# A change to a kernel

A Trainium2 kernel in raw Bass. Each change is traced through the code before it is run; then its result is given, and at the end why.

## The inputs

The reference program's inputs, by name, type and shape:

~~~text
L0_attn_hidden_states: float32 [8, 512, 512]
L0_attn_w_q: float32 [512, 512]
L0_attn_w_kv: float32 [64, 512]
L0_attn_w_proj: float32 [512, 512]
L0_attn_b_proj: float32 [512]
L0_ffn_gate_w: float32 [32, 512]
L0_ffn_gate_bias: float32 [32]
L0_ffn_fc1_w: float32 [256, 512]
L0_ffn_fc2_w: float32 [512, 256]
L0_ffn_w1: float32 [32, 256, 256]
L0_ffn_w2: float32 [32, 256, 256]
L0_ffn_shared_up_w: float32 [1024, 512]
L0_ffn_shared_down_w: float32 [512, 1024]
~~~

## The kernel

This version passes the check below. Parts that the changes do not touch are left out, as marked.

~~~python
import numpy as np
import concourse.bass as bass
from concourse import mybir
from contextlib import ExitStack
F32 = mybir.dt.float32
F32R = mybir.dt.float32r
U32 = mybir.dt.uint32
I32 = mybir.dt.int32
ALU = mybir.AluOpType
ACT = mybir.ActivationFunctionType
AX = mybir.AxisListType
P = 128
B, S, D = 8, 512, 512
T = B * S
TB = S // P
G = T // P
KC = D // P
NH, HD = 16, 32
LAT, INTER, E = 256, 256, 32
# ... lines 20 to 23 left out
ROUTED_SCALE = 2.5
EPS = 1e-5
FG = LAT + E
# ... lines 27 to 29 left out
ROW = LAT + E + 1
# ... lines 31 to 34 left out
COL, _at = {}, 0
for _n, _w in WIDTHS.items():
    COL[_n] = slice(_at, _at + _w)
    _at += _w
NCONST = _at
def at(i, per, n):
    return i * per + (BASE + n)
def three(pe, out, lhs, rhs, first, last):
    (lh, ll), (rh, rl) = lhs, rhs
    pe.matmul(out, ll, rh, start=first, stop=False)
    pe.matmul(out, lh, rl, start=False, stop=False)
    return pe.matmul(out, lh, rh, start=False, stop=last)
def pipeline(eng, stages, turns, per):
# ... lines 48 to 53 left out
            for lag, step in stages:
                step(i, s - lag)
    for s in range(max(lag for lag, _ in stages)):
# ... lines 57 to 63 stand in the diff
        def sem(name):
            return ctx.enter_context(nc.semaphore(name))
        R = 2
        ident = cst[:, COL["ident"]]
        wst = sb("f_wst", [P, KC, FG])
        whi = sb("f_whi", [P, KC, FG], F32R)
        wlo = sb("f_wlo", [P, KC, FG], F32R)
        xt = [sb(f"f_xt{u}", [P, TB, D]) for u in range(R)]
        xn = sb("f_xn", [P, TB, D])
        hi = [sb(f"f_hi{u}", [P, KC, S], F32R) for u in range(R)]
        lo = [sb(f"f_lo{u}", [P, KC, S], F32R) for u in range(R)]
# ... lines 75 to 81 left out
        pt = [ctx.enter_context(nc.psum_tensor(f"f_pt{c}", [P, S], F32)) for c in range(KC)]
        pf = [ctx.enter_context(nc.psum_tensor(f"f_pf{i}", [P, S], F32)) for i in range(TB)]
# ... lines 84 to 101 left out
        def first(i):
            return isinstance(i, int) and i == 0
        @block.sync
        def _(sp):
            for s_ in xnt_saved:
                sp.sem_inc(s_, 16 * BASE)
# ... lines 108 to 112 left out
            def store_halves(i, u):
                sp.wait_ge(lo_made, after(i, u, KC, KC))
# ... lines 115 to 122 left out
        def _(act):
            for s_ in (hi_made, half_made, xl_made):
                act.sem_inc(s_, BASE)
            for s_ in xl_saved:
                act.sem_inc(s_, 16 * BASE)
            act.dma_start(wst[:, :, :], fc1g).then_inc(w_in, 16)
            act.dma_start(ident, consts[:, COL["ident"]]).then_inc(ident_in, 16)
            act.dma_start(cst[:, P:NCONST], consts[:, P:NCONST]).then_inc(cst_in, 16)
            act.wait_ge(w_in, 16)
            nc.scalar.activation(whi[:, :, :], wst[:, :, :], ACT.Copy).then_inc(whi_made, 1)
# ... lines 133 to 135 left out
            def high(i, u):
                act.wait_ge(xnt_done, after(i, u, TB, TB))
                if not first(i):
                    act.wait_ge(xnt_saved[u % R], stored(i, u - R))
                act.wait_ge(fc_done, after(i, u - R, TB, TB))
                for c in range(KC):
                    nc.scalar.activation(hi[u % R][:, c, :], pt[c][:, :], ACT.Copy).then_inc(hi_made, 1)
            def latent(i, u):
                if not first(i):
                    act.wait_ge(xl_saved[u % R], xl_stored(i, u - R))
                act.wait_ge(lg_made, after(i, u - R, TB, TB))
                for t in range(TB):
# ... lines 148 to 154 stand in the diff
        @block.tensor
        def _(pe):
            pe.sem_inc(xnt_done, BASE)
            pe.sem_inc(fc_done, BASE)
            pe.wait_ge(ident_in, 16)
            def turn(i, u):
                pe.wait_ge(lo_made, after(i, u, KC, 0))
                for t in range(TB):
                    pe.wait_ge(xn_made, after(i, u, TB, t + 1))
                    for c in range(KC):
                        mm = pe.transpose(pt[c][:, t * P:(t + 1) * P], xn[:, t, c * P:(c + 1) * P], ident)
                    mm.then_inc(xnt_done, 1)
            def multiply(i, u):
                if first(i) and u == 0:
                    pe.wait_ge(wlo_made, 1)
                pe.wait_ge(lo_made, after(i, u, KC, KC))
                for t in range(TB):
                    pe.wait_ge(xl_made, after(i, u - 1, TB, t + 1))
                    for c in range(KC):
                        tok = slice(t * P, (t + 1) * P)
                        mm = three(pe, pf[t][:, 0:FG], (hi[u % R][:, c, tok], lo[u % R][:, c, tok]),
                                   (whi[:, c, :], wlo[:, c, :]), c == 0, c == KC - 1)
                    mm.then_inc(fc_done, 1)
            pipeline(pe, ((1, turn), (2, multiply)), B // R, R)
        @block.vector
        def _(dve):
            for s_ in (veps_made, xn_made, lo_made, lg_made, chain):
                dve.sem_inc(s_, BASE)
            NC = 3 * TB
            def statistics(i, u):
# ... lines 185 to 189 left out
                dve.sem_inc(passed, 1)
# ... lines 191 to 210 left out
            def low(i, u):
                dve.wait_ge(fc_done, after(i, u - R, TB, TB))
                if not first(i):
                    dve.wait_ge(xnt_saved[u % R], stored(i, u - R))
                for c in range(KC):
                    dve.wait_ge(hi_made, after(i, u, KC, c + 1))
                    nc.vector.tensor_tensor(lo[u % R][:, c, :], pt[c][:, :], hi[u % R][:, c, :].bitcast(F32),
                                            ALU.subtract).then_inc(lo_made, 1)
            def copy_logits(i, u):
                for t in range(TB):
                    dve.wait_ge(xl_made, after(i, u, TB, t + 1))
                    nc.vector.tensor_copy(logits[:, bass.ds(i * R * TB + (u * TB + t), 1), :],
                                          xl[u % R][:, t:t + 1, LAT:FG]).then_inc(lg_made, 1)
# ... lines 224 to 230 stand in the diff
        def sem(name):
            return ctx.enter_context(nc.semaphore(name))
        R, W = 4, 2048
        pieces = []
        for dram, hi, lo in halves:
            for a in range(0, hi.shape[1], W):
# ... lines 237 to 242 stand in the diff
        equal = sb("r_equal", [P, G, E])
        other = sb("r_other", [P, G, E])
# ... lines 245 to 256 left out
        before = [sb(f"r_before{i}", [P, G, E]) for i in range(2)]
# ... lines 258 to 266 left out
        pt = [ctx.enter_context(nc.psum_tensor(f"r_pt{c}", [P, S], F32)) for c in range(4)]
        landed = [sem(f"r_landed{r}") for r in range(R)]
        hi_made, lo_made, proj_in = sem("r_hi_made"), sem("r_lo_made"), sem("r_proj_in")
# ... lines 270 to 275 stand in the diff
        def _(sp):
            sp.dma_start(bia[:, :], bias.partition_broadcast(P)).then_inc(b_in, 16)
            for to, src in ((xh, xnt_hi), (xlo, xnt_lo)):
# ... lines 279 to 281 left out
                    sp.wait_ge(lo_made, k - R + 1)
                sp.dma_start(stage[:, k % R, 0:n], dram).then_inc(landed[k % R], 16)
# ... lines 284 to 292 stand in the diff
        @block.gpsimd
        def _(pool):
            nc.gpsimd.memset(empty[:, :], 0.0).then_inc(empty_made, 1)
            pool.wait_ge(empty_made, 1)
            nc.gpsimd.tensor_copy(empty[:, ROW - 1:ROW].bitcast(U32), cst[:, COL["spare"]]).then_inc(empty_made, 1)
# ... lines 298 to 303 stand in the diff
            pool.wait_ge(tail_sent, 16)
        @block.scalar
        def _(act):
            nc.scalar.activation(score[:, :, :], logits[:, :, :], ACT.Exp, scale=-1.0).then_inc(exp_made, 1)
            act.wait_ge(ones_made, 1)
            nc.scalar.activation(ones_r[:, :], ones[:, :], ACT.Copy).then_inc(rounded, 1)
            nc.scalar.activation(tri_r[:, :], cst[:, COL["tri"]], ACT.Copy).then_inc(rounded, 1)
            for k, (dram, hi, lo, n) in enumerate(pieces):
                act.wait_ge(landed[k % R], 16 * (k // R + 1))
                nc.scalar.activation(hi, stage[:, k % R, 0:n], ACT.Copy).then_inc(hi_made, 1)
        @block.tensor
        def _(pe):
            pe.wait_ge(picked_made, 1)
            pe.wait_ge(rounded, 2)
            for h in range(2):
                half_g = slice(h * G // 2, (h + 1) * G // 2)
                pe.matmul(pt[h][:, :], tri_r[:, :], picked_r[:, half_g, :], start=True, stop=True)
                pe.matmul(pt[2 + h][:, :], ones_r[:, :], picked_r[:, half_g, :], start=True, stop=True).then_inc(counted, 1)
        @block.vector
        def _(dve):
            linked = [0]
            def link(ins):
                linked[0] += 1
                ins.then_inc(chain, 1)
                dve.wait_ge(chain, linked[0])
# ... lines 329 to 362 left out
            link(nc.vector.tensor_tensor(grouped(biased), grouped(biased),
                                         per_group(twice_g).unsqueeze(2).broadcast_to([P, G * NG, GE]), ALU.add))
            for g in range(G):
                last = nc.vector.max(top8[:, g, :], biased[:, g, :])
            link(last)
            for g in range(G):
                last = nc.vector.match_replace(out=other[:, g, :], in_to_replace=top8[:, g, :],
                                               in_values=biased[:, g, :], imm_value=BIG)
            link(last)
            link(nc.vector.tensor_tensor(picked_r[:, :, :], other[:, :, :], biased[:, :, :], ALU.not_equal))
            dve.sem_inc(picked_made, 1)
# ... lines 374 to 382 stand in the diff
                n = G // 2 - h
                link(nc.vector.tensor_copy(before[0][:, h * G // 2 + 1:h * G // 2 + 1 + n, :],
                                           pt[2 + h][:, 0:n * E].rearrange("p (g e) -> p g e", e=E)))
# ... lines 386 to 392 left out
            link(nc.vector.tensor_tensor(count[:, :], earlier_tiles[:, G - 1, :], pt[3][:, (G // 2 - 1) * E:G // 2 * E], ALU.add))
# ... lines 394 to 414 left out
            for g in range(G):
                last = nc.vector.max(top8[:, g, :], other[:, g, :])
# ... lines 417 to 432 left out
HC = NH // KC
SHALF = S // 2
ROWS = [3, 2, 1, 0]
SPC = [0, 128, 384, 768]
NSP = 10 * P
PTC = {0: (0, 0), 1: (512, 128), 3: (896, 384), 2: (1024, 256)}
def q_slot(n):
    return (n - 1) * HC
Q_AT = {q_slot(n): n for n in range(1, KC)}
# ... lines 442 to 446 left out
U_ORDER += ["q0", "kv", "vt"]
QK_AT = {"q1": 0, "q2": 1, "q3": 2, "q0": 3, "kv": 4}
# ... lines 449 to 455 stand in the diff
        def sem(name):
            return ctx.enter_context(nc.semaphore(name))
        def pb(name):
            return ctx.enter_context(nc.psum_tensor(name, [P, S], F32))
        ident = cst[:, COL["ident"]]
        mask = cst[:, COL["mask"]]
        tables = {"q": (cst[:, COL["cosq"]], cst[:, COL["sinq"]]), "k": (cst[:, COL["cosk"]], cst[:, COL["sink"]])}
        (wq_hi, wq_lo), (wkv_hi, wkv_lo), (up_hi, up_lo), (down_hi, down_lo) = [
            [w.rearrange("p (c n) -> p c n", c=c) for w in pair]
            for pair, c in ((wq, KC), (wkv, KC), (wup, KC), (wdown, SC))]
        kv = sb("m_kv", [P, S])
        q = sb("m_q", [P, S])
        rot = sb("m_rot", [P, S])
        qhi = sb("m_qhi", [P, S], F32R)
# ... lines 470 to 481 stand in the diff
        sqhi = sb("m_sqhi", [P, 2, SHALF], F32R)
        sqlo = sb("m_sqlo", [P, 2, SHALF], F32R)
        res = sb("m_res", [P, TB, D])
        bp = sb("m_bp", [P, D])
        row = [sb(f"m_row{u}", [P, ROW]) for u in range(2)]
        idx = [sb(f"m_idx{u}", [P, TOPK], U32) for u in range(2)]
        pidx = sb("m_pidx", [P, E // (G // 2)], U32)
        psS = [pb(f"m_psS{i}") for i in range(2)]
        psT = [pb(f"m_psT{i}") for i in range(2)]
        psO, psU = pb("m_psO"), pb("m_psU")
        psY = [pb(f"m_psY{i}") for i in range(2)]
        dve_passed, pool_passed, sp_passed = sem("m_dve_passed"), sem("m_pool_passed"), sem("m_sp_passed")
        u_done, s_done, t_done, pv_done = sem("m_u_done"), sem("m_s_done"), sem("m_t_done"), sem("m_pv_done")
        y_step, y_done = sem("m_y_step"), sem("m_y_done")
        qk_copied, hi_made = sem("m_qk_copied"), sem("m_hi_made")
        exp_done, relu_made, sqhi_made = sem("m_exp_done"), sem("m_relu_made"), sem("m_sqhi_made")
        ta_out, tb_out, o_out = sem("m_ta_out"), sem("m_tb_out"), sem("m_o_out")
# ... lines 499 to 505 stand in the diff
        row_in = [sem(f"m_row_in{u}") for u in range(2)]
        idx_made = [sem(f"m_idx_made{u}") for u in range(2)]
# ... lines 508 to 511 left out
        block = ctx.enter_context(nc.Block())
# ... lines 513 to 515 left out
        def before(b, c):
            return (b, c - 1) if c else (b - 1, KC - 1)
        @block.sync
        def _(sp):
            def load_tokens(b, h):
                tok = slice(h * SHALF, (h + 1) * SHALF)
                for to, src, landed in ((xh, xnt_hi, xh_in), (xlo, xnt_lo, xlo_in)):
                    sp.dma_start(to[:, :, tok].bitcast(F32),
                                 src[bass.ds(b, 1)].rearrange("a p c s -> (a p) c s")[:, :, tok]).then_inc(landed, 16)
            def stack(b, c, turn):
                sp.wait_ge(hi_made, at(turn, NQK, QK_AT[f"q{c}"] + 1))
                sp.sem_inc(sp_passed, 1)
                sp.wait_ge(s_done, at(b, NH * TB, HC * TB * (c - 1)))
                def move(j, k, src):
                    sp.dma_start(qs[k * HD:(k + 1) * HD, c % 2, j, :].bitcast(F32),
                                 src[j * HD:(j + 1) * HD, :].bitcast(F32)).then_inc(qs_in[c % 2][j], 16)
# ... lines 532 to 537 left out
            for j in range(HC):
                sp.sem_inc(qs_in[0][j], 16 * BASE - NQ)
                sp.sem_inc(qs_in[1][j], 16 * BASE)
            sp.dma_start(bp[:, :], bproj.partition_broadcast(P)).then_inc(bp_in, 16)
# ... lines 542 to 557 left out
        def _(pool):
            for a in sums:
                pool.dma_start(a[T:T + SPARE, :], empty[:, 0:LAT]).then_inc(zeroed, 16)
            with pool.Fori(0, G // 2) as i:
                def pace(n):
                    pool.wait_ge(exp_done, at(i, PACE, 2 * n))
                    pool.sem_inc(pool_passed, 1)
                def fill(j):
                    pool.indirect_dma_start(out=xs, out_offset=bass.IndirectOffsetOnAxis(ap=pidx[:, j:j + 1], axis=0),
                                            in_=empty[:, :], in_offset=None, bounds_check=SLOTS - 1,
                                            oob_is_err=False).then_inc(pads_sent, 16)
                for a in sums:
# ... lines 570 to 586 stand in the diff
                        pool.indirect_dma_start(out=xs, out_offset=bass.IndirectOffsetOnAxis(ap=idx[u][:, k:k + 1], axis=0),
                                                in_=row[u][:, :], in_offset=None).then_inc(sent[u], 16)
                    pool.wait_ge(pidx_made, i + 1)
                    pool.sem_inc(pool_passed, 1)
# ... lines 591 to 594 left out
                pool.sem_inc(pool_passed, 1)
            pool.wait_ge(zeroed, 16 * len(sums) * (1 + G // 2))
        @block.scalar
        def _(act):
            for s_ in (exp_done, relu_made, sqhi_made, ta_out, tb_out, o_out):
                act.sem_inc(s_, BASE)
            act.sem_inc(qk_copied, BASE - 2)
            act.sem_inc(hi_made, BASE - 2)
            act.sem_inc(saved, 16 * BASE)
            def copy_out(b, name):
                act.wait_ge(u_done, at(b, NU, U_AT[name] + 1))
                if name == "kv":
                    act.wait_ge(v_made, at(b, 1, 0))
# ... lines 608 to 610 left out
                nc.scalar.activation((kv if name == "kv" else q)[:, :], psU[:, :], ACT.Copy).then_inc(qk_copied, 1)
            def high(b, name):
                act.wait_ge(rotated, at(b, NQK, QK_AT[name] + 1))
                if name == "kv":
                    act.wait_ge(s_done, at(b, NH * TB, NH * TB))
                    nc.scalar.activation(ks[:, :], kv[0:96, :], ACT.Copy).then_inc(hi_made, 1)
                else:
# ... lines 618 to 621 left out
                    nc.scalar.activation(qhi[:, :], q[:, :], ACT.Copy).then_inc(hi_made, 1)
# ... lines 623 to 626 left out
            with act.Fori(0, B) as b:
                def exps(h, i):
# ... lines 629 to 631 left out
                        act.wait_ge(inv_made, at(b, NH, h - 1))
                    cols = sc[:, h % 2, SPC[i]:SPC[i] + (i + 1) * P]
                    nc.scalar.activation(cols, cols, ACT.Exp, bias=low[:, h % 2, i:i + 1], scale=-1.0,
# ... lines 635 to 648 stand in the diff
                    act.wait_ge(sqhi_made, at(b, NH, s))
                    nc.scalar.activation(relu[:, :], psU[:, 0:SHALF], ACT.Relu).then_inc(relu_made, 1)
# ... lines 651 to 653 left out
                for s in range(NSLOT):
# ... lines 655 to 660 left out
                        tb(t)
                    if s < NH:
# ... lines 663 to 668 stand in the diff
                        ta(t, 2)
                    if s in Q_AT:
# ... lines 671 to 680 stand in the diff
                act.wait_ge(y_out, at(b, 8, 8))
                act.dma_start(partial[bass.ds(b * S, S), :].rearrange("(i p) d -> p i d", p=P),
# ... lines 683 to 685 left out
        def _(dve):
            dve.sem_inc(rot_step, BASE - 2 * 3)
            dve.sem_inc(rotated, BASE - 2)
            dve.sem_inc(lo_made, BASE - 2)
# ... lines 690 to 697 stand in the diff
                r_ = rot[0:96, :] if name == "kv" else rot[:, :]
                cos, sin = (a[0:96, :] if name == "kv" else a for a in tables["k" if name == "kv" else "q"])
                if 0 in parts:
                    dve.wait_ge(qk_copied, at(b, NQK, n + 1))
                    dve.wait_ge(rotated, at(b, NQK, n))
                    dve.sem_inc(dve_passed, 1)
                    nc.vector.stream_shuffle(r_, x_, [(i + HD // 2) % HD for i in range(HD)]).then_inc(rot_step, 1)
# ... lines 705 to 710 left out
            def low_part(b, name):
                dve.wait_ge(hi_made, at(b, NQK, QK_AT[name] + 1))
                dve.wait_ge(rotated, at(b, NQK, QK_AT[name] + 1))
                if name == "kv":
                    nc.vector.tensor_tensor(ks[HD:2 * HD, :], kv[HD:2 * HD, :], ks[HD:2 * HD, :].bitcast(F32),
                                            ALU.subtract).then_inc(lo_made, 1)
                else:
                    c = int(name[1:])
                    bb, cc = before(b if c else b + 1, c)
                    for j in range(HC):
                        dve.wait_ge(qs_in[cc % 2][j], stacked(bb, cc))
# ... lines 722 to 729 stand in the diff
                rotate(-1, name)
            for name in ("q0", "kv"):
                low_part(-1, name)
            place_values(-1)
            with dve.Fori(0, B) as b:
                def mask_and_min(h, i):
# ... lines 736 to 742 left out
                    dve.sem_inc(dve_passed, 1)
# ... lines 744 to 746 left out
                def scale(h):
# ... lines 748 to 750 left out
                    for i in range(TB):
                        cols = sc[:, h % 2, SPC[i]:SPC[i] + (i + 1) * P]
                        last = nc.vector.tensor_scalar(cols, cols, inv[:, h % 2, i:i + 1], None, ALU.mult)
                    last.then_inc(scaled, 1)
# ... lines 755 to 763 left out
                def add_result(k, i):
                    dve.wait_ge(y_done, at(b, 8, 2 * k + i + 1))
# ... lines 766 to 803 left out
        @block.tensor
        def _(pe):
# ... lines 806 to 812 stand in the diff
                if last.startswith("up"):
                    pe.wait_ge(relu_made, at(b, NH, int(last[2:]) + 1))
                elif last == "vt":
                    pe.wait_ge(v_made, at(b, 1, 1 - back))
                else:
                    pe.wait_ge(qk_copied, at(b, NQK, QK_AT[last] + 1))
            def project(b, name, whi, wlo):
# ... lines 820 to 823 left out
                for c in range(KC):
                    mm = three(pe, psU[:, :], (whi[:, c, :], wlo[:, c, :]), (xh[:, c, :], xlo[:, c, :]),
                               c == 0, c == KC - 1)
                mm.then_inc(u_done, 1)
# ... lines 828 to 830 left out
            def turn_values(b):
                bank_free(b, "vt")
                pe.wait_ge(rotated, at(b, NQK, QK_AT["kv"] + 1))
                for i in range(TB):
                    mm = pe.transpose(psU[:, i * P:(i + 1) * P], kv[:, i * P:(i + 1) * P], ident)
                mm.then_inc(u_done, 1)
# ... lines 837 to 839 left out
            with pe.Fori(0, B) as b:
                def up(s):
# ... lines 842 to 844 left out
                    for c in range(KC):
                        mm = three(pe, psU[:, 0:SHALF], (up_hi[:, c, cols], up_lo[:, c, cols]),
                                   (xh[:, c, tok], xlo[:, c, tok]), c == 0, c == KC - 1)
                    mm.then_inc(u_done, 1)
                def down(s):
# ... lines 850 to 853 left out
                    for i in range(2):
                        tok = slice(i * P, (i + 1) * P)
                        mm = three(pe, psY[i][:, :], (sqhi[:, s % 2, tok], sqlo[:, s % 2, tok]),
                                   (down_hi[:, s % 8, :], down_lo[:, s % 8, :]), s % 8 == 0, s % 8 == 7)
                    mm.then_inc(y_step, 1)
                    if s % 8 == 7:
                        pe.wait_ge(y_step, at(b, NH, s + 1))
                        pe.sem_inc(y_done, 2)
                def scores(h, i):
                    k = h * TB + ROWS.index(i)
                    c = h // HC
                    if i == ROWS[0]:
                        pe.wait_ge(qs_in[c % 2][h % HC], stacked(b, c))
# ... lines 867 to 873 left out
                def transposes(h, g):
                    if g == 0:
                        pe.wait_ge(scaled, at(b, NH, h + 1))
                        pe.wait_ge(ta_out, at(b, 2 * NH, 2 * h))
                        todo = [(0, 0, i) for i in range(4)]
                    elif g == 1:
                        pe.wait_ge(tb_out, at(b, NH, h))
                        todo = [(1, 1, i) for i in range(1, 4)] + [(1, 3, 3)]
                    else:
                        pe.wait_ge(ta_out, at(b, 2 * NH, 2 * h + 1))
                        todo = [(0, 2, i) for i in range(2, 4)]
                    for bank, j, i in todo:
                        first, query = PTC[j]
# ... lines 887 to 909 stand in the diff
                    pe.wait_ge(y_out, at(b, 8, 2 * (k + 1) + i + 1))
                    tok = slice((2 * k + i) * P, (2 * k + i + 1) * P)
                    for c in range(KC):
                        mm = pe.matmul(psY[i][:, :], ot[:, c, tok], wproj[:, c, :], start=(c == 0), stop=(c == KC - 1))
                    mm.then_inc(y_done, 1)
                for s in range(NSLOT):
# ... lines 916 to 928 left out
                        transposes(t, 1)
                    if s < NH:
# ... lines 931 to 944 stand in the diff
                attention_result(0, 1)
                turn_values(b)
                attention_result(1, 0)
                attention_result(1, 1)
NR = 16
NY = 4
WR = 2
def experts(nc, w1, w2, cst, experts_dram, xs, sums):
    with ExitStack() as ctx:
        def sb(name, shape, dt=F32):
            return ctx.enter_context(nc.sbuf_tensor(name, shape, dt))
        def sem(name):
            return ctx.enter_context(nc.semaphore(name))
        def pb(name):
            return ctx.enter_context(nc.psum_tensor(name, [P, S], F32))
# ... lines 960 to 964 left out
        row = [sb(f"e_row{u}", [P, ROW]) for u in range(NR)]
# ... lines 966 to 969 left out
        psX, psH, psT, psY = ([pb(f"e_ps{n}{u}") for u in range(2)] for n in "XHTY")
# ... lines 971 to 974 left out
        row_in = [sem(f"e_row_in{u}") for u in range(NR)]
        x_turned, h_done, h_turned, y_done = sem("e_x_turned"), sem("e_h_done"), sem("e_h_turned"), sem("e_y_done")
# ... lines 977 to 983 left out
        def first(i, u, n):
            return isinstance(i, int) and i * NR + u < n
        @block.sync
        def _(sp):
            sp.dma_start(table[:, :], experts_dram.rearrange("(a n) -> a n", a=1)).then_inc(table_in, 16)
# ... lines 989 to 1047 left out
        def _(pe):
# ... lines 1049 to 1051 left out
            def turn_x(i, u):
                pe.wait_ge(row_in[u], i * 16 + 16)
                for c in range(LC):
                    mm = pe.transpose(psX[u % 2][:, c * P:(c + 1) * P], row[u % NR][:, c * P:(c + 1) * P], ident)
# ... lines 1056 to 1059 left out
            def product(i, u, w, out, lhs, done):
                e = expert[u % NR]
                for c in range(LC):
                    mm = pe.matmul(out[u % 2][:, 0:INTER], lhs[u % 2][:, c * P:(c + 1) * P],
# ... lines 1064 to 1069 left out
            def turn_h(i, u):
                pe.wait_ge(relu_made, num(i, u, 1))
                for c in range(IC):
                    mm = pe.transpose(psT[u % 2][:, c * P:(c + 1) * P], relu[u % 2][:, c * P:(c + 1) * P], ident)
# ... lines 1074 to 1080 left out
def combine(nc, fc2, cst, sums, partial, out):
    R = 8
    with ExitStack() as ctx:
        def sb(name, shape, dt=F32):
            return ctx.enter_context(nc.sbuf_tensor(name, shape, dt))
        def sem(name):
            return ctx.enter_context(nc.semaphore(name))
# ... lines 1088 to 1093 left out
        psT, psO = ([ctx.enter_context(nc.psum_tensor(f"c_ps{n}{u}", [P, S], F32)) for u in range(2)] for n in "TO")
# ... lines 1095 to 1099 left out
        def _(sp):
            for s_ in saved:
                sp.sem_inc(s_, 16 * BASE)
            with sp.Fori(0, G // R) as i:
                for u in range(R):
                    rows = bass.ds(i * R * P + u * P, P)
# ... lines 1106 to 1138 left out
        def _(pe):
            pe.sem_inc(turned, BASE)
            pe.sem_inc(done, BASE)
            def turn(i, u):
                pe.wait_ge(y_made, at(i, R, u + 1))
                pe.wait_ge(yt_made, at(i, R, u - 1))
                for c in range(LC):
                    mm = pe.transpose(psT[u % 2][:, c * P:(c + 1) * P], y[u % 2][:, c * P:(c + 1) * P], ident)
                mm.then_inc(turned, 1)
            def multiply(i, u):
# ... lines 1149 to 1152 left out
                for c in range(LC):
                    mm = pe.matmul(psO[u % 2][:, :], yt[u % 2][:, c * P:(c + 1) * P], w[:, c, :],
                                   start=(c == 0), stop=(c == LC - 1))
                mm.then_inc(done, 1)
            pipeline(pe, ((0, turn), (1, multiply)), G // R, R)
def constant_table():
# ... lines 1159 to 1168 left out
    base = ((np.arange(0, HD, 2, dtype=f) + f(0.4 * HD)) / f(1.4 * HD)).astype(f)
    xs = (base[None] ** ((t - S // 2) / f(128))[:, None]).astype(f)
    d = p % HD
    cos, sin, xs = (np.asarray(a[:, d % (HD // 2)].T, np.float64) for a in (np.cos(freqs.astype(np.float64)), np.sin(freqs.astype(np.float64)), xs))
    sign = np.where(d < HD // 2, -1.0, 1.0)[:, None]
    w = float(f(HD ** -0.5))
    c[:, COL["cosq"]], c[:, COL["sinq"]] = -w * cos * xs, -w * sign * sin * xs
    c[:, COL["cosk"]], c[:, COL["sink"]] = w * cos / xs, w * sign * sin / xs
    c[:, COL["token"]] = np.arange(G)[None] * P + p[:, None]
    c[:, COL["earlier"]] = np.tril(np.ones((NG, NG)), -1).reshape(1, -1)
    c[:, COL["tile"]] = np.arange(3)[None] + 3 * p[:, None]
    c[:, COL["lane"]] = p[:, None]
    c[:, COL["spare"]] = T + p[:, None]
    return c
# ... lines 1183 to 1189 stand in the diff
    partial = nc.dram_tensor("partial", (T, D), F32, kind="Internal").ap()
    with ExitStack() as ctx:
        cst = ctx.enter_context(nc.sbuf_tensor("cst", [P, NCONST], F32))
# ... lines 1193 to 1214 stand in the diff
    return np.ascontiguousarray(w.reshape(chunks, P, -1).transpose(1, 0, 2).reshape(P, -1))
def per_expert(w):
    w = w.transpose(0, 2, 1).reshape(E, LC, P, -1)
    return np.ascontiguousarray(w.transpose(2, 0, 1, 3).reshape(P, -1))
def kernel(L0_attn_hidden_states, L0_attn_w_q, L0_attn_w_kv, L0_attn_w_proj, L0_attn_b_proj, L0_ffn_gate_w,
# ... lines 1220 to 1226 left out
    arrays = {
        "x": np.ascontiguousarray(a(L0_attn_hidden_states).reshape(T, D)),
# ... lines 1229 to 1247 left out
~~~

## The check

Each version is built for the chip and then run in the instruction-level simulator with its race detector on. The run must end, and the outputs must be finite and agree with the reference within bounds. A version can fail by a data race, a semaphore race, a deadlock, NaN or inf, wrong values, a read of memory that it has not written, or a refusal by the build. The simulator fills memory that was never written with NaN and refuses most reads of bytes that still belong to an earlier tile.

## Change 1, to the kernel above

~~~diff
--- before.py
+++ after.py
@@ -57,7 +57,7 @@
         for lag, step in stages:
             if s < lag:
                 step(turns, s - lag)
-def front(nc, x, consts, fc1g, xnt_hi, xnt_lo, xlat, cst, logits):
+def front(nc, x, consts, fc1g, xnt_hi, xnt_lo, rows, cst, logits):
     with ExitStack() as ctx:
         def sb(name, shape, dt=F32):
             return ctx.enter_context(nc.sbuf_tensor(name, shape, dt))
@@ -148,7 +148,7 @@
                     act.wait_ge(fc_done, after(i, u, TB, t + 1))
                     nc.scalar.activation(xl[u % R][:, t, :], pf[t][:, 0:FG], ACT.Copy).then_inc(xl_made, 1)
                 act.wait_ge(xl_made, after(i, u, TB, TB))
-                act.dma_start(xlat[bass.ds(i * R * S + u * S, S), :].rearrange("(i p) l -> p i l", p=P),
+                act.dma_start(rows[bass.ds(i * R * S + u * S, S), 0:LAT].rearrange("(i p) l -> p i l", p=P),
                               xl[u % R][:, :, 0:LAT]).then_inc(xl_saved[u % R], 16)
             pipeline(act, ((0, root), (1, high), (2, latent)), B // R, R)
             act.wait_ge(cst_in, 16)
@@ -224,7 +224,7 @@
             dve.wait_ge(whi_made, 1)
             nc.vector.tensor_tensor(wlo[:, :, :], wst[:, :, :], whi[:, :, :].bitcast(F32), ALU.subtract).then_inc(wlo_made, 1)
             pipeline(dve, ((0, statistics), (1, low), (0, normalise), (2, copy_logits)), B // R, R)
-def routing(nc, xnt_hi, xnt_lo, xh, xlo, bias, cst, logits, weights_sb, slots_sb, pads_sb, empty, xs, experts_dram, halves, proj_in_sb, wproj):
+def routing(nc, xnt_hi, xnt_lo, xh, xlo, bias, cst, logits, rows, slots_sb, pads_sb, empty, xs, experts_dram, halves, proj_in_sb, wproj):
     with ExitStack() as ctx:
         def sb(name, shape, dt=F32):
             return ctx.enter_context(nc.sbuf_tensor(name, shape, dt))
@@ -237,6 +237,7 @@
                 z = min(hi.shape[1], a + W)
                 pieces.append((dram[:, a:z], hi[:, a:z], lo[:, a:z], z - a))
         stage = sb("r_stage", [P, R, W])
+        tagged = sb("r_tagged", [P, G, ROW - LAT])
         bia = sb("r_bias", [P, E])
         score = sb("r_score", [P, G, E])
         biased = sb("r_biased", [P, G, E])
@@ -270,6 +271,7 @@
         chain, b_in, exp_made, picked_made = sem("r_dve_chain"), sem("r_b_in"), sem("r_exp_made"), sem("r_picked_made")
         counted, ones_made, rounded, x_in = sem("r_counted"), sem("r_ones_made"), sem("r_rounded"), sem("r_x_in")
         empty_made, tail_sent = sem("r_empty_made"), sem("r_tail_sent")
+        weighed, tagged_saved, named = sem("r_weighed"), sem("r_tagged_saved"), sem("r_named")
         expert_made, expert_saved, copied = sem("r_expert_made"), sem("r_expert_saved"), sem("r_copied")
         block = ctx.enter_context(nc.Block())
         @block.sync
@@ -284,9 +286,13 @@
             sp.dma_start(proj_in_sb, wproj).then_inc(proj_in, 16)
             for halves_of in (xnt_hi, xnt_lo):
                 sp.dma_start(halves_of[B], halves_of[0]).then_inc(copied, 16)
+            sp.wait_ge(named, 1)
+            sp.wait_ge(weighed, 1)
+            sp.dma_start(rows[:, LAT:ROW].rearrange("(g p) r -> p g r", p=P), tagged[:, :, :]).then_inc(tagged_saved, 16)
             sp.wait_ge(expert_made, 1)
             sp.dma_start(experts_dram.rearrange("(p q) -> p q", p=P), expert_i[:, :]).then_inc(expert_saved, 16)
             sp.wait_ge(expert_saved, 16)
+            sp.wait_ge(tagged_saved, 16)
             sp.wait_ge(proj_in, 16)
             sp.wait_ge(copied, 32)
             sp.wait_ge(x_in, 32)
@@ -298,6 +304,7 @@
             pool.wait_ge(empty_made, 2)
             pool.dma_start(xs[FULL_TILES * P:SLOTS, :].rearrange("(a p) r -> p a r", p=P),
                            empty[:, :].unsqueeze(1).broadcast_to([P, E, ROW])).then_inc(tail_sent, 16)
+            nc.gpsimd.tensor_copy(tagged[:, :, E:E + 1].bitcast(U32), cst[:, COL["token"]].unsqueeze(2)).then_inc(named, 1)
             for k, (dram, hi, lo, n) in enumerate(pieces):
                 pool.wait_ge(hi_made, k + 1)
                 nc.gpsimd.tensor_tensor(lo, stage[:, k % R, 0:n], hi.bitcast(F32), ALU.subtract).then_inc(lo_made, 1)
@@ -374,9 +381,10 @@
             link(nc.vector.tensor_tensor(score[:, :, :], score[:, :, :], picked[:, :, :], ALU.mult))
             link(nc.vector.tensor_reduce(token_sum[:, :], score[:, :, :], AX.X, ALU.add))
             link(nc.vector.reciprocal(token_sum[:, :], token_sum[:, :]))
-            link(nc.vector.scalar_tensor_tensor(out=weights_sb[:, :, :], in0=score[:, :, :], scalar=ROUTED_SCALE,
+            link(nc.vector.scalar_tensor_tensor(out=tagged[:, :, 0:E], in0=score[:, :, :], scalar=ROUTED_SCALE,
                                                 in1=token_sum[:, :].unsqueeze(2).broadcast_to([P, G, E]),
                                                 op0=ALU.mult, op1=ALU.mult))
+            dve.sem_inc(weighed, 1)
             dve.wait_ge(counted, 2)
             link(nc.vector.memset(before[0][:, 0, :], 0.0))
             for h in range(2):
@@ -449,7 +457,7 @@
 NQK = len(QK_AT)
 NU = len(U_ORDER)
 U_AT = {n: k for k, n in enumerate(U_ORDER)}
-def middle(nc, x, bproj, xnt_hi, xnt_lo, xh, xlo, xlat, wq, wkv, wproj, wup, wdown, cst, weights_sb, slots_sb, pads_sb, empty, xs, sums, partial):
+def middle(nc, x, bproj, xnt_hi, xnt_lo, xh, xlo, rows, wq, wkv, wproj, wup, wdown, cst, slots_sb, pads_sb, empty, xs, sums, partial):
     with ExitStack() as ctx:
         def sb(name, shape, dt=F32):
             return ctx.enter_context(nc.sbuf_tensor(name, shape, dt))
@@ -470,12 +478,12 @@
         qlo = sb("m_qlo", [P, S], F32R)
         qs = sb("m_qs", [96, 2, HC, S], F32R)
         ks = sb("m_ks", [96, S], F32R)
-        vpad = sb("m_vpad", [P, TB, 7 * HD])
+        vals = sb("m_vals", [P, TB, HD])
         sc = sb("m_sc", [P, 2, NSP])
         low = sb("m_low", [P, 2, TB])
         total = sb("m_total", [P, 2, TB])
         inv = sb("m_inv", [P, 2, TB])
-        pt = sb("m_pt", [P, 2, NSP])
+        pt = sb("m_pt", [P, HC, NSP])
         ot = sb("m_ot", [P, KC, S])
         relu = sb("m_relu", [P, SHALF])
         sq = sb("m_sq", [P, SHALF])
@@ -499,7 +507,6 @@
         rot_step, rotated, lo_made, v_made = sem("m_rot_step"), sem("m_rotated"), sem("m_lo_made"), sem("m_v_made")
         s_out, inv_made, scaled = sem("m_s_out"), sem("m_inv_made"), sem("m_scaled")
         sq_made, sqlo_made, res_made, y_out = sem("m_sq_made"), sem("m_sqlo_made"), sem("m_res_made"), sem("m_y_out")
-        vpad_clear = sem("m_vpad_clear")
         xh_in, xlo_in, bp_in, res_in = sem("m_xh_in"), sem("m_xlo_in"), sem("m_bp_in"), sem("m_res_in")
         qs_in = [[sem(f"m_qs_in{u}_{j}") for j in range(HC)] for u in range(2)]
         saved = sem("m_saved")
@@ -570,17 +577,13 @@
                     pool.dma_start(a[bass.ds(i * 2 * P, 2 * P), :].rearrange("(g p) l -> p g l", p=P),
                                    empty[:, 0:LAT].unsqueeze(1).broadcast_to([P, 2, LAT])).then_inc(zeroed, 16)
                 for u in range(2):
-                    pool.dma_start(row[u][:, 0:LAT], xlat[bass.ds(i * 2 * P + u * P, P), :]).then_inc(row_in[u], 16)
-                    nc.gpsimd.tensor_copy(row[u][:, LAT:LAT + E].unsqueeze(1),
-                                          weights_sb[:, bass.ds(i * 2 + u, 1), :]).then_inc(idx_made[u], 1)
-                    nc.gpsimd.tensor_copy(row[u][:, ROW - 1:ROW].bitcast(U32),
-                                          cst[:, bass.ds(i * 2 + (COL["token"].start + u), 1)]).then_inc(idx_made[u], 1)
+                    pool.dma_start(row[u][:, :], rows[bass.ds(i * 2 * P + u * P, P), :]).then_inc(row_in[u], 16)
                     nc.gpsimd.tensor_copy(idx[u][:, :].unsqueeze(1),
                                           slots_sb[:, bass.ds(i * 2 + u, 1), :]).then_inc(idx_made[u], 1)
                 nc.gpsimd.tensor_copy(pidx[:, :], pads_sb[:, bass.ds(i * 2, 2)]).then_inc(pidx_made, 1)
                 for u in range(2):
                     pool.wait_ge(row_in[u], i * 16 + 16)
-                    pool.wait_ge(idx_made[u], i * 3 + 3)
+                    pool.wait_ge(idx_made[u], i + 1)
                     pool.sem_inc(pool_passed, 1)
                     for k in range(TOPK):
                         pace(u * TOPK + k)
@@ -635,14 +638,18 @@
                                          accum_out=total[:, h % 2, i:i + 1]).then_inc(exp_done, 1)
                 def tb(h):
                     act.wait_ge(t_done, at(b, 3 * NH, 3 * h + 2))
-                    nc.scalar.activation(pt[:, h % 2, 512:1024], psT[1][:, :], ACT.Copy).then_inc(tb_out, 1)
+                    nc.scalar.activation(pt[:, h % HC, 512:1024], psT[1][:, :], ACT.Copy).then_inc(tb_out, 1)
                 def ta(h, c):
                     act.wait_ge(t_done, at(b, 3 * NH, 3 * h + (1 if c == 0 else 3)))
                     if c == 0:
-                        act.wait_ge(pv_done, at(b, NH, h - 1))
-                        nc.scalar.activation(pt[:, h % 2, 0:512], psT[0][:, :], ACT.Copy).then_inc(ta_out, 1)
+                        act.wait_ge(pv_done, at(b, KC, h // HC))
+                        nc.scalar.activation(pt[:, h % HC, 0:512], psT[0][:, :], ACT.Copy).then_inc(ta_out, 1)
                     else:
-                        nc.scalar.activation(pt[:, h % 2, 1024:1280], psT[0][:, 0:256], ACT.Copy).then_inc(ta_out, 1)
+                        nc.scalar.activation(pt[:, h % HC, 1024:1280], psT[0][:, 0:256], ACT.Copy).then_inc(ta_out, 1)
+                def keep(c):
+                    act.wait_ge(pv_done, at(b, KC, c + 1))
+                    act.wait_ge(y_done, at(b, 8, 0))
+                    nc.scalar.activation(ot[:, c, :], psO[:, :], ACT.Copy).then_inc(o_out, 1)
                 def shared(s):
                     act.wait_ge(u_done, at(b, NU, U_AT[f"up{s}"] + 1))
                     act.wait_ge(sq_made, at(b, NH, s))
@@ -663,6 +670,8 @@
                         exps(s, ROWS[3])
                     if s < NH:
                         shared(s)
+                    if s < NH and s % HC == 1 and s > 1:
+                        keep(s // HC - 1)
                     if s - 2 in Q_AT:
                         high(b, f"q{Q_AT[s - 2]}")
                     if t >= 0:
@@ -671,10 +680,8 @@
                         copy_out(b, f"q{Q_AT[s]}")
                     if s == NH:
                         copy_out(b, "q0")
-                    if t >= 0 and t % HC == HC - 1:
-                        act.wait_ge(pv_done, at(b, NH, t + 1))
-                        act.wait_ge(y_done, at(b, 8, 0))
-                        nc.scalar.activation(ot[:, t // HC, :], psO[:, :], ACT.Copy).then_inc(o_out, 1)
+                    if s == NH:
+                        keep(KC - 1)
                 high(b, "q0")
                 copy_out(b, "kv")
                 high(b, "kv")
@@ -690,8 +697,6 @@
             dve.sem_inc(v_made, BASE - 1)
             for s_ in (s_out, inv_made, scaled, sq_made, sqlo_made, res_made, y_out):
                 dve.sem_inc(s_, BASE)
-            nc.vector.memset(vpad[:, :, :], 0.0).then_inc(vpad_clear, 1)
-            dve.wait_ge(vpad_clear, 1)
             def rotate(b, name, parts=(0, 1)):
                 n = QK_AT[name]
                 x_ = kv[0:96, :] if name == "kv" else q[:, :]
@@ -722,8 +727,8 @@
                     nc.vector.tensor_tensor(qlo[:, :], q[:, :], qhi[:, :].bitcast(F32), ALU.subtract).then_inc(lo_made, 1)
             def place_values(b):
                 dve.wait_ge(u_done, at(b, NU, U_AT["vt"] + 1))
-                dve.wait_ge(pv_done, at(b, NH, NH))
-                nc.vector.tensor_copy(vpad[:, :, 3 * HD:4 * HD],
+                dve.wait_ge(pv_done, at(b, KC, KC))
+                nc.vector.tensor_copy(vals[:, :, :],
                                       psU[:, :].rearrange("p (t n) -> p t n", n=P)[:, :, 3 * HD:4 * HD]
                                       ).then_inc(v_made, 1)
             for name in ("q0", "kv"):
@@ -806,7 +811,6 @@
             for s_ in (s_done, t_done, pv_done, y_step, y_done):
                 pe.sem_inc(s_, BASE)
             pe.sem_inc(u_done, BASE - 3)
-            pe.wait_ge(vpad_clear, 1)
             def bank_free(b, name):
                 k = U_AT[name]
                 last, back = (U_ORDER[k - 1], 0) if k else (U_ORDER[-1], 1)
@@ -887,23 +891,22 @@
                         to = (first + i * P - query) % 512
                         mm = pe.transpose(psT[bank][:, to:to + P], sc[:, h % 2, SPC[i] + j * P:SPC[i] + (j + 1) * P], ident)
                     mm.then_inc(t_done, 1)
-                def values(h, key_tiles):
-                    if h % HC == 0:
-                        pe.wait_ge(o_out, at(b, KC, h // HC))
-                    if h == 0:
-                        pe.wait_ge(v_made, at(b, 1, 0))
+                def values(c, key_tiles):
+                    last = HC * c + HC - 1
                     for j in key_tiles:
                         if j == 0:
-                            pe.wait_ge(ta_out, at(b, 2 * NH, 2 * h + 1))
+                            pe.wait_ge(ta_out, at(b, 2 * NH, 2 * last + 1))
+                            pe.wait_ge(o_out, at(b, KC, c))
+                            if c == 0:
+                                pe.wait_ge(v_made, at(b, 1, 0))
                         elif j == 1:
-                            pe.wait_ge(tb_out, at(b, NH, h + 1))
+                            pe.wait_ge(tb_out, at(b, NH, last + 1))
                         elif j == 2:
-                            pe.wait_ge(ta_out, at(b, 2 * NH, 2 * h + 2))
+                            pe.wait_ge(ta_out, at(b, 2 * NH, 2 * last + 2))
                         first, query = PTC[j]
-                        place = (HC - 1 - h % HC) * HD
-                        mm = pe.matmul(psO[:, query:S], vpad[:, j, place:place + P],
-                                       pt[:, h % 2, first:first + S - query],
-                                       start=(h % HC == 0 and j == 0), stop=(h % HC == HC - 1 and j == 2))
+                        for n in range(HC):
+                            mm = pe.matmul(psO[n * HD:(n + 1) * HD, query:S], vals[:, j, :], pt[:, n, first:first + S - query],
+                                           start=(j == 0), stop=(j == 2), tile_position=(0, n * HD))
                     if j == 2:
                         mm.then_inc(pv_done, 1)
                 def attention_result(k, i):
@@ -931,14 +934,14 @@
                         up(s)
                     if t >= 0:
                         transposes(t, 2)
-                    if t >= 0:
-                        values(t, (0,))
+                    if t >= 0 and t % HC == HC - 1:
+                        values(t // HC, (0,))
                     if s in Q_AT:
                         queries(b, Q_AT[s])
                     if s == NH:
                         queries(b, 0)
-                    if t >= 0:
-                        values(t, (1, 3, 2))
+                    if t >= 0 and t % HC == HC - 1:
+                        values(t // HC, (1, 3, 2))
                 project(b, "kv", wkv_hi, wkv_lo)
                 pe.wait_ge(o_out, at(b, KC, KC))
                 attention_result(0, 0)
@@ -1183,7 +1186,7 @@
 def build(nc, x, w_fc1_gate, gate_bias, wq, wkv, wproj, bproj, wup, wdown, w1, w2, wfc2, consts, out):
     xnt_hi = nc.dram_tensor("xnt_hi", (B + 1, P, KC, S), F32, kind="Internal").ap()
     xnt_lo = nc.dram_tensor("xnt_lo", (B + 1, P, KC, S), F32, kind="Internal").ap()
-    xlat = nc.dram_tensor("xlat", (T, LAT), F32, kind="Internal").ap()
+    rows = nc.dram_tensor("rows", (T, ROW), F32, kind="Internal").ap()
     slot_rows = nc.dram_tensor("slot_rows", (SLOTS, ROW), F32, kind="Internal").ap()
     experts_dram = nc.dram_tensor("tile_experts", (3 * P,), I32, kind="Internal").ap()
     sums = [nc.dram_tensor(f"sums{u}", (T + SPARE, LAT), F32, kind="Internal").ap() for u in range(2)]
@@ -1193,22 +1196,22 @@
         with ExitStack() as inner:
             def sb(name, shape, dt=F32):
                 return inner.enter_context(nc.sbuf_tensor(name, shape, dt))
-            weights_sb = sb("weights", [P, G, E])
             slots_sb = sb("slots", [P, G, TOPK], U32)
             pads_sb = sb("pads", [P, E], U32)
             empty = sb("empty", [P, ROW])
-            logits = sb("logits", [P, G, E])
-            front(nc, x, consts, w_fc1_gate, xnt_hi, xnt_lo, xlat, cst, logits)
             halves = {n: tuple(sb(f"{n}_{h}", [P, w.shape[1]], F32R) for h in ("hi", "lo"))
                       for n, w in (("wq", wq), ("wkv", wkv), ("wup", wup), ("wdown", wdown))}
             halves = {n: tuple(a[:, :] for a in pair) for n, pair in halves.items()}
             proj = sb("proj", [P, KC, D])
             xh, xlo = (sb(n, [P, KC, S], F32R) for n in ("xh", "xlo"))
-            routing(nc, xnt_hi, xnt_lo, xh, xlo, gate_bias, cst, logits, weights_sb, slots_sb, pads_sb, empty, slot_rows, experts_dram,
-                    [(w, *halves[n]) for n, w in (("wkv", wkv), ("wq", wq), ("wup", wup), ("wdown", wdown))],
-                    proj[:, :, :].rearrange("p c n -> p (c n)"), wproj)
-            middle(nc, x, bproj, xnt_hi, xnt_lo, xh, xlo, xlat, halves["wq"], halves["wkv"], proj, halves["wup"], halves["wdown"],
-                   cst, weights_sb, slots_sb, pads_sb, empty, slot_rows, sums, partial)
+            with ExitStack() as early:
+                logits = early.enter_context(nc.sbuf_tensor("logits", [P, G, E], F32))
+                front(nc, x, consts, w_fc1_gate, xnt_hi, xnt_lo, rows, cst, logits)
+                routing(nc, xnt_hi, xnt_lo, xh, xlo, gate_bias, cst, logits, rows, slots_sb, pads_sb, empty, slot_rows, experts_dram,
+                        [(w, *halves[n]) for n, w in (("wkv", wkv), ("wq", wq), ("wup", wup), ("wdown", wdown))],
+                        proj[:, :, :].rearrange("p c n -> p (c n)"), wproj)
+            middle(nc, x, bproj, xnt_hi, xnt_lo, xh, xlo, rows, halves["wq"], halves["wkv"], proj, halves["wup"], halves["wdown"],
+                   cst, slots_sb, pads_sb, empty, slot_rows, sums, partial)
         experts(nc, w1, w2, cst, experts_dram, slot_rows, sums)
         combine(nc, wfc2, cst, sums, partial, out)
 def columns(w, chunks):
~~~

### Trace

1. The hunks in order.
- `front`: the latent store goes to `rows[..., 0:LAT]` rather than `xlat`.
- `routing`: a new buffer `tagged` [P, 32, 33]; new semaphores `weighed`, `tagged_saved`, `named`. SP gets a DMA into `rows[:, LAT:ROW]`, Pool a token copy, and DVE writes weights into `tagged` instead of `weights_sb`.
- `middle`: `vpad` becomes `vals` [P, 4, 32]; `pt` goes from 2 to 4 head slots; `vpad_clear` goes.
- Pool there: one DMA loads the whole row; `idx_made` counts 1 per trip.
- ACT: `pt[:, h % HC]`, `pv_done` counted per group of four heads, and the `psO` copy moved to `keep`.
- PE: `values(c, ...)` issues four column-tiled matmuls per key tile.
- `build`: `weights` goes, `logits` moves to an inner stack, and the weight halves are allocated before `front`.

2. Who writes every byte of `rows`? Columns 0:256 come from `front`, row `i*1024 + u*512 + t*128 + p`. Columns 256:289 come from `rows[:, LAT:ROW].rearrange("(g p) r -> p g r", p=P)`, row g*128+p, matching `tagged[p, g, :]`. The logits are placed at `i * R * TB + (u * TB + t)`, the same g. ROW = 256+32+1 = 289 and `tagged` is 33 wide: 32 weights, then the token. All columns are covered, and the two writers touch different bytes.

3. Is `tagged` complete before SP reads it? The weight write is wrapped in `link`, which waits on `chain` at completion, and only then comes `dve.sem_inc(weighed, 1)`. The token copy carries `named` on the instruction itself. SP waits for both. DVE writes 0:E and Pool writes E:E+1, which are disjoint. The token copy has shape [P,32,1] on both sides, converts fp32 to U32 as the removed copy did, and stays in SBUF, so it is legal on Pool. `cst` was loaded in `front`, where ACT waits `cst_in`.

4. Could SP's new waits form a cycle? They come after all its loads and the `wproj` and `halves_of` DMAs. Pool's token copy stands before the pieces loop, behind only `empty_made` and a DMA issue. DVE reaches `weighed` before `counted` and before `expert_made`. Nothing printed on DVE waits for an SP step behind them. SP ends with `sp.wait_ge(tagged_saved, 16)`, so the DMA has landed before the block ends.

5. Pool in `middle`: `row[u][:, :]` from `rows[ds, :]` is [128, 289] on both sides, and it waits `row_in` at i*16+16. Each trip now has one increment of `idx_made[u]`, and the wait is i+1: trip 0 needs 1, trip 15 needs 16. The overwrite of `row[u]` next trip depends on the waits in the omitted lines 591 to 594; the former latent DMA into the same buffer stood in the same place. The removed compute writes leave only that DMA as writer.

6. The column-tiled matmul. Stationary `vals[:, j, :]` is K=128, M=32; moving is `pt[:, n, ...]`, at most 512 columns; output is `psO[n*32:(n+1)*32, query:S]`. The Trainium skill's TensorE page ties the row position to the operand's start partition, 0 here, and the column to the output's start, n*32: `tile_position=(0, n * HD)` agrees. Both operands are plain F32.

7. Do four open groups in one bank clear one another? The PSUM page says a `first_mm` clears the bank only in the quadrants written, and each n is its own quadrant. j=0 covers all 512 columns with start; j=1, 3, 2 add on columns 128:, 384:, 256:. Different column tiles may use one bank at the same time. `pv_done` rides the n=3 matmul of j=2, and matmuls complete in program order.

8. Are the reads of `pt` ready? For c=0, last=3: j=0 waits `ta_out` 2*3+1=7 (`ta(3,0)`, hence heads 0 to 2 as well); j=1 waits `tb_out` 4; j=3 reads 896:1024, within tb's 512:1024; j=2 waits `ta_out` 8. For c=3 the values are 31, 16, 32. j=0 also waits `o_out` c, so `psO` was copied out, and `v_made` when c is 0.

9. May ACT overwrite `pt` too soon? `ta(h, 0)` waits `at(b, KC, h // HC)`: head 4 waits for 1, head 15 for 3, and head 0 of batch 1 for 4. This precedes slot h%4's first write. tb and the second ta follow the first ta in the per-head `t_done` order, though the line that calls `ta(t, 0)` is left out.

10. Can `keep` deadlock? The lag of t is left out. If it were 2, `keep(0)` at s=5 would stand before `ta(3, 2)`, which `pv_done` 1 needs. However, ACT runs `exps(s, ROWS[3])` in place on `sc[:, s % 2]` before `ta(t, 2)`, while PE's transposes of t still read `sc[:, t % 2]`. Lag 2 would put both on one slot with different heads, so lag 1 is what the printed lines fit.
With lag 1, PE does `values(0)` in slot 4 after ACT's `ta(3, 2)` in slot 4, and `keep(0)` follows in slot 5. `values(1)` in slot 8 needs `o_out` 1, already made. At s=16, t=15: `ta(15, 2)`, `copy_out` of q0, then `keep(3)`; PE issues `queries(b, 0)` before the last values. No cycle.
`attention_result` waits `o_out` KC, four keeps.

11. `vals`: `place_values` writes all [P, 4, 32], so no memset is needed. Its wait at b=-1 is `at(-1, 4, 4)` = BASE, the initial value; later it is four per batch. All printed uses of `vpad_clear` are removed together. `keep` waits `y_done` at (b, 8, 0), guarding `ot` as before.

12. Space in `middle`: pt +10240, vals −3072, weights −4096, logits −4096, a net of −1024 bytes. This closes. `routing`: −4096 +4224 = +128 bytes, small.

13. Space in `front`, which now lies above the halves. Halves are (2048+512+4096+4096)*2*4 = 86016; proj 8192; xh and xlo 16384; together 110592. `front` prints 13824+16384+8192+32768 = 71168, and two xl of 4608 bring 80384. `logits` 4096, slots, pads and empty about 2300, `cst` about 11500. That is near 208900 of about 212,800. Lines 75 to 81 hold further scratch, and the widths are left out, so the total cannot be closed; small statistics buffers would fit in about 4 KB.

14. Weighing: no ordering, shape or count fault found. The riskiest new access is the four-quadrant accumulation in `psO`, closed by `start=(j == 0)` per quadrant and `pe.wait_ge(o_out, at(b, KC, c))`. A refusal for space in `front` is the residual doubt. The forecast is a pass.

Verdict before the run: it passes the check (chance of passing: 78 in 100).

### Result

The version passed the check. It also gave the right result on a Trainium2 chip.

## Why change 1 passed

A near version read memory that it had not written, or went out of bounds:

~~~text
RuntimeError: Attempt to read data for sbuf tensor m_pt (id: 83) accessed memory that's potentially conflicting with
  - r_tagged (line 230, 
~~~

From that version to this one:

~~~diff
--- before.py
+++ after.py
@@ -935,5 +935,5 @@
                     if t >= 0:
                         transposes(t, 2)
-                    if t % HC == HC - 1:
+                    if t >= 0 and t % HC == HC - 1:
                         values(t // HC, (0,))
                     if s in Q_AT:
@@ -941,5 +941,5 @@
                     if s == NH:
                         queries(b, 0)
-                    if t % HC == HC - 1:
+                    if t >= 0 and t % HC == HC - 1:
                         values(t // HC, (1, 3, 2))
                 project(b, "kv", wkv_hi, wkv_lo)
~~~

The call of `values` is now gated on the last head of a group of four: `if t >= 0 and t % HC == HC - 1:`. The place most easily broken is the slot before any head is ready, where `t` is -1 (its definition is left out; the existing `t >= 0` tests and the near run imply it).

In Python `-1 % 4` is 3, so without `t >= 0` the test holds and `values(-1, ...)` is emitted. There `last` is `4 * -1 + 3`, or -1. In batch 0 its waits ask for `ta_out` at BASE - 1, `tb_out` at BASE, `ta_out` at BASE and `o_out` at BASE - 1. The initial increments meet all four, and `c == 0` is false, so `v_made` is not awaited. Nothing holds back matmuls that read `pt` before ACT has filled it.

The near version differs only in the two missing `t >= 0` tests. Its message is a read of `m_pt` on bytes that still belong to `r_tagged`, an earlier tensor at that address. The rule is the checker's, from the message. In the passing kernel before the change, `if t >= 0:` stood directly before both calls.

With the guard, the first call is `values(0, ...)` at `t` = 3, behind `ta_out` 7, `tb_out` 4 and `ta_out` 8, counted above BASE.

The trace in hindsight. Steps 8 and 9 decided the forecast: they show that a group of four heads has filled `pt` before it is read and is not overwritten too soon. The omission is that no step ran the slot with `t` = -1 or named the `t >= 0` guard, the very test the near version lacks, and step 14 named the quadrant accumulation as the riskiest access instead. Step 10's lag of 1 was inferred from printed lines, since the definition of `t` is left out, and the near run agrees that `t` reaches -1. Step 13's widths were partly estimated, and step 5 leaned on omitted waits. The pass settles the space doubt for `front`, and the chip run gave the right result.

To carry over. When a per-item call in a lagged loop becomes one call per group, run the warm-up index through the new test: in Python -1 modulo the group size selects the group's last member, and waits computed from a negative index can already be met.
